# A change to a kernel

A Trainium2 kernel in raw Bass. Each change is traced through the code before it is run; then its result is given, and at the end why.

## The inputs

From the reference program:

~~~python
kernel_name = 'mk_flamingo_gated_d4_seqx_r4_de1ee5'
~~~

The reference program's inputs, by name, type and shape:

~~~text
x: float32 [8, 256, 256]
ctx_1024: float32 [8, 256, 256]
mask_Bx1xSxS2_ik1: int32 [8, 1, 256, 256]
g_xattn: float32 [4]
g_ffn: float32 [4]
L0_ffn_routing_token: float32 [256]
L0_ffn_light_gamma: float32 [256]
L0_ffn_light_w1: float32 [256, 128]
L0_ffn_light_b1: float32 [128]
L0_ffn_light_w2: float32 [128, 256]
L0_ffn_light_b2: float32 [256]
L0_ffn_heavy_gamma: float32 [256]
L0_ffn_heavy_w1: float32 [256, 1024]
L0_ffn_heavy_b1: float32 [1024]
L0_ffn_heavy_w2: float32 [1024, 256]
L0_ffn_heavy_b2: float32 [256]
L1_xattn_Wq: float32 [256, 256]
L1_xattn_bq: float32 [256]
L1_xattn_Wk: float32 [256, 256]
L1_xattn_bk: float32 [256]
L1_xattn_Wv: float32 [256, 256]
L1_xattn_bv: float32 [256]
L1_xattn_Wo: float32 [256, 256]
L1_xattn_bo: float32 [256]
L1_ffn_Wr: float32 [256, 8]
L1_ffn_W1: float32 [8, 256, 1024]
L1_ffn_b1: float32 [8, 1024]
L1_ffn_W2: float32 [8, 1024, 256]
L1_ffn_b2: float32 [8, 256]
L2_xattn_W_q: float32 [256, 256]
L2_xattn_W_k: float32 [256, 256]
L2_xattn_W_v: float32 [256, 256]
L2_xattn_W_o: float32 [256, 256]
L2_xattn_b_o: float32 [256]
L2_ffn_norm_weight: float32 [256]
L2_ffn_gate_w: float32 [8, 256]
L2_ffn_w1: float32 [8, 512, 256]
L2_ffn_b1: float32 [8, 512]
L2_ffn_w2: float32 [8, 256, 512]
L2_ffn_b2: float32 [8, 256]
L3_xattn_Wq: float32 [256, 256]
L3_xattn_bq: float32 [256]
L3_xattn_Wkv: float32 [256, 512]
L3_xattn_bkv: float32 [512]
L3_xattn_Wo: float32 [256, 256]
L3_xattn_bo: float32 [256]
L3_ffn_w1: float32 [1024, 256]
L3_ffn_conv_w: float32 [1024, 1, 3]
L3_ffn_conv_b: float32 [1024]
L3_ffn_w2: float32 [256, 1024]
~~~

## The kernel

This version passes the check below. Parts that the changes do not touch are left out, as marked.

~~~python
from contextlib import ExitStack
import numpy as np
import concourse.bass as bass
from concourse import mybir
F32 = mybir.dt.float32
F32R = mybir.dt.float32r
BF16 = mybir.dt.bfloat16
I32 = mybir.dt.int32
U32 = mybir.dt.uint32
ALU = mybir.AluOpType
ACT = mybir.ActivationFunctionType
AX = mybir.AxisListType
ds = bass.ds
P = 128
B, S, D = 8, 256, 256
# ... lines 16 to 18 left out
KC = D // P
GROUPS = T // 512
# ... lines 21 to 30 left out
SLOTS = 4
# ... lines 32 to 35 left out
NJ = {0: 9, 1: 8, 2: 4}
# ... lines 37 to 42 left out
LATE = (AHEAD, AHEAD + 5, T // P + AHEAD, 2 * T // P + 2, NT)
CUTS = 4
# ... lines 45 to 63 left out
def _columns():
    at = 0
    for name, n in [("gate", 8), ("bq1", 2), ("bk1", 2), ("bq3", 2), ("bk3", 2), ("bv1", 2), ("bv3", 2), ("gamma_l", 2), ("gamma_h", 2),
                    ("b1_0", 9), ("norm_w", 2), ("conv_w", 24), ("conv_b", 8),
                    ("part", 1)]:
# ... lines 69 to 72 left out
def build(nc, io, upto=8):
    ctx = ExitStack()
    with ctx:
        def sb(name, shape, dt=F32, stack=ctx):
            return stack.enter_context(nc.sbuf_tensor(name, shape, dt))
        def sem(name, n=None):
            if n is None:
                return ctx.enter_context(nc.semaphore(name))
            return [ctx.enter_context(nc.semaphore(f"{name}{i}")) for i in range(n)]
# ... lines 82 to 87 left out
        wproj = sb("wproj", [P, 4, KC, D])
        ident = sb("ident", [P, P])
        bar = sb("bar", [P, P], BF16)
        ones = sb("ones", [P, P])
        nm = sb("nm", [P, 2, P])
        cols = sb("cols", [P, NCOL])
        tg = sb("tg", [P, 8])
        st6 = sb("st6", [P, TILES, 6])
        mv = sb("mv", [P, TILES, 2])
        sml = sb("sml", [P, 12, TILES])
        s1 = sb("s1", [P, TILES])
        bob = sb("bob", [P, D])
        wg = sb("wg", [P, KC, EXPERTS])
        gt = sb("gt", [P, 16, TILES])
        eq = sb("eq", [P, 2, TILES, 8])
        picked = sb("picked", [P, TILES, 8], BF16)
        ones_b = sb("ones_b", [P, P], BF16)
        tri_b = sb("tri_b", [P, P], BF16)
        scan = sb("scan", [P, 2, TILES, 8])
        escan = sb("escan", [P, 4, 8])
        posf = sb("posf", [P, 2, TILES])
        pos = sb("pos", [P, 2, TILES], U32)
        tile_e = sb("tile_e", [P, 3, NT])
        table = sb("table", [1, 3, NT], I32)
        upto_e = sb("upto_e", [1, 8], I32)
        gone = sb("gone", [P, 2])
        iotas = sb("iotas", [P, P])
        tri = sb("tri", [P, P])
        zero = sb("zero", [P, 1])
        yo = sb("yo", [P, 2, D])
        q3 = sb("q3", [P, 8])
        ws = ExitStack()
        wslot = sb("wslot", [P, 2, 4096], F32, ws)
        wslots = wslot[:].rearrange("p s n -> p (s n)")
        def col(name, i=0, parts=P):
# ... lines 123 to 139 stand in the diff
            return q_parts[:, g % 2, 1]
        def v_heads(t, n):
            return vpad[:, t:t + n, 0:HEADS * (DH + 1)].rearrange("p t (h d) -> p t h d", d=DH + 1)
        oTs = probs
        at.close()
        ft = ExitStack()
        f0 = ExitStack()
        w0p = sb("w0p", [P, 2, 2, W0 // 2], F32R, f0)
        x0h = sb("x0h", [P, KC, T], F32R, f0)
        x0l = sb("x0l", [P, KC, T], F32R, f0)
        xn0 = sb("xn0", [P, 2, 4, D], F32, f0)
        h0f = sb("h0f", [P, 2, 512], F32, f0)
        h0h = sb("h0h", [P, 3, 512], F32R, f0)
        h0l = sb("h0l", [P, 3, 512], F32R, f0)
        b2b = sb("b2b", [P, 2, D], F32, f0)
        f0.close()
        f3 = ExitStack()
        xn2f = sb("xn2f", [P, 2, 4, D], F32, f3)
        nT = sb("nT", [P, KC, T], BF16, f3)
        bcast = sb("bcast", [P, GROUPS, 512], F32, f3)
        hid = sb("hid", [P, 2, NJ3, 512], F32, f3)
        act3 = sb("act3", [P, 2, NJ3, 512], F32, f3)
        n2 = sb("n2", [P, NJ3, 512], BF16, f3)
        q3g = sb("q3g", [P, 2, 4, 4], F32, f3)
        amx = sb("amx", [P, 512], F32, f3)
        f3.close()
        ws.close()
        fs = ExitStack()
        weights = sb("weights", [P, 3, 2, RING], F32R, fs)
        xn2 = sb("xn2", [P, 2, 4, D], F32, fs)
        rs = ExitStack()
        lgT = sb("lgT", [8, 512], F32, rs)
        rs.close()
        xg = sb("xg", [P, 2, D], F32, fs)
# ... lines 174 to 217 left out
        stage_i = wproj[:].rearrange("p w c n -> p (w c n)").bitcast(I32).rearrange("p (b m n) -> p b m n", b=2, m=2)
# ... lines 219 to 226 left out
        def ctx_at(g):
            return xnT[:, :, g * 512:(g + 1) * 512]
        xt = nc.dram_tensor("x_tokens", (T, D), F32, kind="Internal").ap()
        ys = nc.dram_tensor("ys_sorted", (NT * P, D), F32, kind="Internal").ap()
        parts = nc.dram_tensor("qk_parts", (2, 2, 2 * DH, PAIRS, T), F32, kind="Internal").ap()
        PS = ctx.enter_context(nc.psum_tensor("PS", [P, 8, 512], F32))
# ... lines 233 to 242 left out
        khi_done, klo_done = sem("khi_done"), sem("klo_done")
        qhi_done, qlo_done, v_done = sem("qhi_done"), sem("qlo_done"), sem("v_done")
        k_out, q_out = sem("k_out", 2), sem("q_out", 2)
        stack_in = sem("stack_in", SLOTS)
# ... lines 247 to 255 left out
        lg_mm, lg_done, lgn_mm, route_e = sem("lg_mm"), sem("lg_done"), sem("lgn_mm"), sem("route_e")
        route_v = [None] + sem("route_v", 2)
        w0_in, w0b_in, w_in, wg_in = sem("w0_in"), sem("w0b_in"), sem("w_in", 2), sem("wg_in")
        h_mm, h_done = {0: sem("h0_mm"), 3: sem("h3_mm")}, {0: sem("h0_done"), 3: sem("h3_done")}
        x0l_done, w0_scaled, w0h_done, w0l_done = sem("x0l_done"), sem("w0_scaled"), sem("w0h_done"), sem("w0l_done")
        h0h_done, h0l_done = sem("h0h_done"), sem("h0l_done")
        y_mm, y_done = {0: sem("y0_mm"), 3: sem("y3_mm")}, sem("y_done", LAYERS)
        bias_in, pos_mm, placed, tables = sem("bias_in"), sem("pos_mm"), sem("placed"), sem("tables")
        pre_done, split_hi, split_done, late_in = sem("pre_done"), sem("split_hi"), sem("split_done"), sem("late_in", 3)
        xt_out, hot_done, idx_mm, idx_done, xq_in = sem("xt_out"), sem("hot_done"), sem("idx_mm"), sem("idx_done"), sem("xq_in", 2 + (AHEAD - 2) // 2)
        xg_in, xg_mm, xh_done, xl_done = sem("xg_in", 2), sem("xg_mm"), sem("xh_done"), sem("xl_done")
        e_done, hid_mm, gelu_done = sem("e_done"), sem("hid_mm"), sem("gelu_done")
        ht_mm, hh_done, hl_done = sem("ht_mm"), sem("hh_done"), sem("hl_done")
        tiles_done, yo_done, ys_out, yg_in = sem("tiles_done"), sem("yo_done"), sem("ys_out", 2), sem("yg_in", 8)
        bias_scaled, bias_added = sem("bias_scaled"), sem("bias_added")
        q3_mm, q3_v, q3_p = sem("q3_mm"), sem("q3_v"), sem("q3_p")
        row_mm, bc_done, tap_done, cv_v, cv_done = sem("row_mm"), sem("bc_done"), sem("tap_done"), sem("cv_v"), sem("cv_done")
        diag_done, cv_mm = sem("diag_done"), sem("cv_mm")
        amx_mm, hrow_mm, q3_rows = sem("amx_mm"), sem("hrow_mm"), sem("q3_rows")
        silu_done, n2_done = sem("silu_done"), sem("n2_done")
        out_done = sem("out_done")
        lo_l = [l for l in range(LAYERS) if 2 * l < upto]
        ffn = lambda l: 2 * l + 1 < upto
        def ln_ready(l, u):
            if u == 0:
                return x_in[GROUPS - 1], 16
            if u % 2:
                return xo_done[l], OUT[l]
            return y_done[l - 1], FED[l - 1]
        def xT_bank(u, g):
            if u == 1:
                return (0, 2, 2, 2)[g]
            if u in HALVES:
                return (4, 4, 4, 0)[g]
# ... lines 290 to 295 stand in the diff
            n = GROUPS * l + g
            return out[n % 2], 32 * (n // 2 + 1)
        def rows_of(n, r, g):
            return parts[n][:, DH * r:DH * r + DH].rearrange("h d c t -> (d c) h t")[:, :, g * 512:(g + 1) * 512]
        def hid_bank(p):
            return 6 if p else 1
        def fed(l):
            return (yo_done, NT * l) if l in (1, 2) else (y_done[l], FED[l])
        def added(k):
            return k // 4 * 4 + (1, 3, 2, 4)[k % 4]
        def xn_slot(u, g):
            if u == 1 and g < 2:
                return xn0[:, g]
            if u in (3, 5, 7) and g >= 2:
                return (xn2f if u == 7 else xn2)[:, g - 2]
            return xng[:, g % 2]
        block = ctx.enter_context(nc.Block())
        @block.sync
        def _(sp):
            def load_ctx(g):
                sp.dma_start(ctx_at(g), io["ctxT"][:, g * 512:(g + 1) * 512].rearrange("(c p) t -> p c t", p=P)
                             ).then_inc(ctx_in[g], 16)
            for g in range(GROUPS):
                sp.dma_start(x_res[:, 4 * g:4 * g + 4, :],
                             io["x"][g * 512:(g + 1) * 512, :].rearrange("(t p) d -> p t d", p=P)).then_inc(x_in[g], 16)
                if g == 0:
                    sp.dma_start(ident[:], io["ident"]).then_inc(const_in, 16)
                    sp.dma_start(cols[:], io["cols"]).then_inc(const_in, 16)
                load_ctx(g)
# ... lines 325 to 331 stand in the diff
                sp.wait_ge(qlo_done, GROUPS * l + g + 1)
                for r, part in enumerate((q_hi(g), q_lo(g))):
                    sp.dma_start(rows_of(0, r, g), part.bitcast(F32)).then_inc(q_out[g % 2], 16)
            def load_ternary():
                sp.wait_ge(y_done[2], 24)
                sp.dma_start(wslot[:, 0, 0:2048].rearrange("p (c h) -> p c h", c=KC),
                             io["W1_3"].rearrange("(c p) h -> p c h", p=P)).then_inc(w0_in, 16)
                sp.dma_start(wslot[:, 1, 0:2048].rearrange("p (j d) -> p j d", d=D),
                             io["W2_3"].rearrange("(j p) d -> p j d", p=P)).then_inc(w0_in, 16)
            def load_proj(l):
                sp.wait_ge(xo_done[l - 1], B)
                sp.dma_start(wproj[:], io[f"wproj_{l}"].rearrange("w (c p) n -> p w c n", p=P)
                             ).then_inc(wproj_in, 16)
                sp.dma_start(bob[:], io[f"bo_{l}"]).then_inc(wproj_in, 16)
            for l in lo_l:
                if l in (1, 2):
                    if l == 2:
                        sp.wait_ge(lg_mm, GROUPS + 1)
                    sp.dma_start(wg[:], io[f"wg_{l}"].rearrange("(c p) e -> p c e", p=P)).then_inc(wg_in, 16)
                if l == 0:
                    def load_mask(b):
                        for m, name in enumerate(("mask", "maskT")):
                            sp.dma_start(stage_i[:, b % 2, m].rearrange("p (a n) -> p a n", a=2),
                                         io[name][b * S:(b + 1) * S, :].rearrange("(a p) n -> p a n", p=P)
                                         ).then_inc(mask_in[b % 2], 16)
                    for b in range(2):
                        load_mask(b)
                if l == 0:
                    def load_v(g):
                        sp.dma_start(v_in[:, 4 * g:4 * g + 4, :],
                                     io["ctx"][g * 512:(g + 1) * 512, :].rearrange("(t p) d -> p t d", p=P)).then_inc(x_in[g], 16)
                    for g in range(GROUPS):
                        if g == 2:
                            load_v(0)
# ... lines 366 to 373 left out
                elif l == 1:
# ... lines 375 to 389 left out
                if l == 0:
                    w1 = wslots[:, 0:KC * NJ[0] * P].rearrange("p (c h) -> p c h", c=KC)
                    w2 = wslots[:, KC * NJ[0] * P:W0].rearrange("p (j d) -> p j d", d=D)
                    for k, n in enumerate(W0_STEPS):
# ... lines 394 to 438 left out
                        store_tile(i - 3, (i - 3) % 2)
                    load_proj(l + 1)
                    for i in range(NT - 3, NT):
                        store_tile(i, i % 2)
            if upto == 8:
                for g in range(GROUPS):
                    sp.wait_ge(y_done[3], 4 * (g + 1))
                    sp.dma_start(io["out"].rearrange("(t p) d -> p t d", p=P)[:, 4 * g:4 * g + 4, :],
                                 x_res[:, 4 * g:4 * g + 4, :]).then_inc(out_done, 16)
                sp.wait_ge(out_done, 16 * GROUPS)
            else:
                if upto % 2:
                    sp.wait_ge(xo_done[upto // 2], OUT[upto // 2])
                else:
                    sp.wait_ge(*ln_ready(upto // 2, upto))
                sp.dma_start(io["out"].rearrange("(t p) d -> p t d", p=P), x_res[:]).then_inc(out_done, 16)
                sp.wait_ge(out_done, 16)
        @block.gpsimd
        def _(pool):
            nc.gpsimd.memset(zero[:], 0.0).then_inc(padded, 1)
            def pad_v():
                nc.gpsimd.memset(v_heads(0, TILES)[:, :, :, DH:DH + 1], 1.0).then_inc(padded, 1)
                nc.gpsimd.memset(vpad[:, :, HEADS * (DH + 1):], 0.0).then_inc(padded, 1)
            pad_v()
            def load_expert(l, e):
                slot, h = e % 2, NJ[l] * P
                nc.gpsimd.dma_start(w_raw(e)[:, 0:KC * h].rearrange("p (c h) -> p c h", c=KC),
                                    io[f"W1_{l}"][e * D:(e + 1) * D, :].rearrange("(c p) h -> p c h", p=P)
                                    ).then_inc(w_in[slot], 16)
                nc.gpsimd.dma_start(w_raw(e)[:, KC * h:2 * KC * h].rearrange("p (j d) -> p j d", d=D),
                                    io[f"W2_{l}"][e * h:(e + 1) * h, :].rearrange("(j p) d -> p j d", p=P)
                                    ).then_inc(w_in[slot], 16)
            def load_stack(l, b, at):
# ... lines 472 to 478 stand in the diff
                    nc.gpsimd.dma_start(stack[MAXROW:MAXROW + 65:64, b % SLOTS, 1].rearrange("p c n -> p (c n)"),
                                        io["ones_rows"]).then_inc(stack_in[b % SLOTS], 16)
                pool.wait_ge(*stored((q_out, k_out)[of], l, b // 2))
                rows = lambda r, n: stack[64 * h + DH * r:64 * h + DH * (r + n), b % SLOTS, of]
                part = parts[of, h][:, :, b * S:(b + 1) * S]
                first, both = (0, 1) if of else (2, 0)
                nc.gpsimd.dma_start(rows(first, 1), part[0:DH]).then_inc(stack_in[b % SLOTS], 16)
                nc.gpsimd.dma_start(rows(both, 2), part).then_inc(stack_in[b % SLOTS], 16)
            def scale_bo(l):
                pool.wait_ge(wproj_in, PROJ_IN[l])
                pool.wait_ge(gates, 1)
                nc.gpsimd.tensor_scalar(bob[:], bob[:], tg[:, l:l + 1], None, ALU.mult).then_inc(bias_scaled, 1)
            def add_bo(l, b):
                if b == 0:
                    pool.wait_ge(bias_scaled, 2 + l)
                    pool.wait_ge(xn_ready, GROUPS * (2 * l + 1))
                x = x_res[:, 2 * b:2 * b + 2, :]
                nc.gpsimd.tensor_tensor(x, x, bob[:].unsqueeze(1).broadcast_to([P, 2, D]), ALU.add).then_inc(bias_added, 1)
            def scale_w1(c):
                if c == 0:
                    pool.wait_ge(w0_in, 64)
                w1 = wslots[:, 0:KC * NJ[0] * P].rearrange("p (c h) -> p c h", c=KC)
                nc.gpsimd.tensor_scalar(w1[:, c, 0:P], w1[:, c, 0:P], col("gamma_l", c), None, ALU.mult).then_inc(w0_scaled, 1)
                nc.gpsimd.tensor_scalar(w1[:, c, P:], w1[:, c, P:], col("gamma_h", c), None, ALU.mult).then_inc(w0_scaled, 1)
            def lows(half, q):
                n = W0 // 2 // W0_CUTS
                at = slice(q * n, (q + 1) * n)
                pool.wait_ge(w0h_done, W0_CUTS * half + q + 1)
                pool.wait_ge(sc_mm, 2 * PAIRS * (6 + half))
                nc.gpsimd.tensor_tensor(w0p[:, half, 1, at], wslots[:, half * W0 // 2 + q * n:half * W0 // 2 + (q + 1) * n],
                                        w0p[:, half, 0, at].bitcast(F32), ALU.subtract).then_inc(w0l_done, 1)
            def put_rows(l, n):
                j, c, b = QUADS * l + n, 2 * n % PAIRS, 2 * n // PAIRS
                pool.wait_ge(mt_done, j + 1)
                nc.gpsimd.dma_start(stack[MAXROW:MAXROW + 65:64, b % SLOTS, 0, c:c + 2, :].rearrange("p c n -> p (c n)"),
                                    mt[:, j % 4, :]).then_inc(row_in[j % 4], 16)
            for l in lo_l:
# ... lines 516 to 561 left out
                if l == 3 and ffn(3):
                    pool.wait_ge(o_done, QUADS * 4)
                    for j, c in enumerate(CONV_PE):
                        for tap in range(3):
                            nc.gpsimd.tensor_scalar(diag(j, tap), ident[:], col("conv_w", tap * NJ3 + c), None, ALU.mult
# ... lines 567 to 582 left out
                if l in (1, 2) and ffn(l):
# ... lines 584 to 586 left out
                    def split(e):
                        slot, late, pieces = e % 2, range(LATE[e - 1], LATE[e]) if e < 5 else (), 2 * CUTS
# ... lines 589 to 593 left out
                        for q in range(CUTS):
                            at = slice(q * n // CUTS, (q + 1) * n // CUTS)
                            w, wh, wl = w_raw(e)[:, at], w_hi(e)[:, at], w_lo(e)[:, at]
                            if q == 0:
                                pool.wait_ge(w_in[slot], 32 * (EXPERTS // 2 * (l - 1) + e // 2 + 1))
# ... lines 599 to 603 left out
                            ins = nc.gpsimd.tensor_tensor(wl, w, wh.bitcast(F32), ALU.subtract)
# ... lines 605 to 618 left out
                    def normalise(g):
                        u, xn = 2 * l + 1, xn_slot(2 * l + 1, g)
                        for t in range(4):
                            at = 4 * g + t
                            ins = nc.gpsimd.tensor_scalar(xn[:, t, :], x_res[:, at, :], mv[:, at, 0:1],
                                                          sml[:, 8 if l == 1 else 11, at:at + 1], ALU.subtract, ALU.mult)
# ... lines 625 to 648 left out
                        split(e)
                    pool.wait_ge(split_done, EXPERTS * l)
                    pool.wait_ge(placed, l)
                    for p in range(2):
                        pool.wait_ge(ys_out[p], 16 * ((NT + 1 - p) // 2) * l)
                    for k in range(FED[l]):
                        if k >= 8:
                            pool.wait_ge(y_done[l], added(k - 8))
                        nc.gpsimd.indirect_dma_start(yg[:, k, :], None, ys,
                                                     bass.IndirectOffsetOnAxis(pos[:, k % 2, k // 2:k // 2 + 1], 0)
                                                     ).then_inc(yg_in[k % 8], 16)
        @block.tensor
        def _(pe):
            pe.wait_ge(const_in, 32)
            def transposes(u, g):
                if u in HALVES:
                    pe.wait_ge(xo_done[u // 2], 2 * g + 2)
                else:
                    pe.wait_ge(xn_ready, GROUPS * u + g + 1)
                at = xT_bank(u, g)
                if u in (4, 6) and g == 1:
                    pe.wait_ge(klo_done, GROUPS * (u // 2 + 1))
                same = [n for n in range(g) if xT_bank(u, n) == at]
                if same:
                    pe.wait_ge(*((x0l_done, same[-1] + 1) if u == 1 else (xT_done, GROUPS * (u - 1) + same[-1] + 1)))
                for c in range(KC):
                    for t in range(4):
                        x = x_res[:, 4 * g + t] if u in HALVES else xn_slot(u, g)[:, t]
                        mm = pe.transpose(PS[:, at + c, t * P:(t + 1) * P], x[:, c * P:(c + 1) * P], ident[:])
                mm.then_inc(xT_mm, 1)
            def keys_values(l, g):
                p = g % 2
                pe.wait_ge(ctx_in[g], 16 * (l + 1))
# ... lines 682 to 692 stand in the diff
                    pe.wait_ge(v_done, GROUPS * l + g)
                for t in range(4):
                    for kc in range(KC):
                        mm = pe.matmul(PS[:, 4 + t // 2, (t % 2) * D:(t % 2 + 1) * D],
                                       ctx_at(g)[:, kc, t * P:(t + 1) * P], wproj[:, 2, kc, :],
                                       start=(kc == 0), stop=(kc == KC - 1))
                mm.then_inc(v_mm, 1)
            def queries(l, g):
                pe.wait_ge(xT_done, GROUPS * (2 * l - 1) + g + 1)
                if l == 1 and g + 1 < GROUPS:
                    transposes(2 * l, g + 1)
# ... lines 704 to 709 stand in the diff
                        pe.wait_ge(qlo_done, GROUPS * l + same[-1] + 1)
                for oc in range(KC):
                    for kc in range(KC):
                        mm = pe.matmul(PS[:, at + oc, :], wproj[:, 0, kc, oc * P:(oc + 1) * P],
                                       xnT[:, kc, ds(g * 512, 512)], start=(kc == 0), stop=(kc == KC - 1))
                mm.then_inc(q_mm, 1)
            def project(l):
                if l == 0:
                    for g in range(GROUPS):
                        transposes(0, g)
                    pe.wait_ge(consts, 3)
                    return
                if l == 1:
                    for g in range(GROUPS):
                        if g == GROUPS - 1:
                            transposes(2, 0)
                        keys_values(l, g)
                    for g in range(GROUPS):
                        queries(l, g)
                else:
                    u = 2 * l
                    keys_values(l, 0)
                    keys_values(l, 1)
                    keys_values(l, 2)
                    transposes(u, 0)
                    keys_values(l, 3)
                    queries(l, 0)
                    transposes(u, 1)
                    transposes(u, 2)
                    queries(l, 1)
                    queries(l, 2)
                    transposes(u, 3)
                    queries(l, 3)
            def attend(l):
                for n in range(QUADS + BACK):
                    k = n - KEY
                    for m in range(2):
# ... lines 747 to 758 left out
                        elif 0 <= n - TIMES_V < QUADS:
                            times_v(l, n - TIMES_V)
            def scores_nat(l, t):
                s, b, c = STEPS * l + t, t // PAIRS, t % PAIRS
                if t == 0:
                    pe.wait_ge(qlo_done, GROUPS * (l + 1))
                    pe.wait_ge(klo_done, GROUPS * (l + 1))
                    if l:
                        pe.wait_ge(v_done, GROUPS * (l + 1))
                if c == 0:
                    loads = sum(x % SLOTS == b % SLOTS for x in range(B)) * l + b // SLOTS + 1
                    pe.wait_ge(stack_in[b % SLOTS], 128 * loads + 16 * (l + 1))
                if s:
                    pe.wait_ge(max_done, 2 * s - 1)
                q, kk = stack[:, b % SLOTS, 0, c], stack[:, b % SLOTS, 1, c]
# ... lines 774 to 789 left out
            def scores_key(l, t):
# ... lines 791 to 795 left out
                q, kk = stack[:, b % SLOTS, 0, c], stack[:, b % SLOTS, 1, c]
# ... lines 797 to 838 left out
            def out_transposes(l, b):
# ... lines 840 to 843 left out
                for kc in range(KC):
                    for qt in range(2):
                        mm = pe.transpose(PS[:, p, kc * 256 + qt * P:kc * 256 + (qt + 1) * P],
                                          onat[:, 2 * b + qt, kc * P:(kc + 1) * P], ident[:])
                mm.then_inc(oTr_mm, 1)
            def out_project(l, b):
# ... lines 850 to 853 left out
                for qt in range(2):
                    o = PS[:, 2 + p, qt * D:(qt + 1) * D]
                    for kc in range(KC):
                        mm = pe.matmul(o, oTs[:, p, kc * 256 + qt * P:kc * 256 + (qt + 1) * P], wproj[:, 3, kc, :],
                                       start=(kc == 0), stop=(kc == KC - 1))
                mm.then_inc(wo_mm, 1)
            def router_means(l):
# ... lines 861 to 864 left out
                for kc in range(KC):
                    mm = pe.matmul(PS[:, 7, 0:EXPERTS], ones[:], wg[:, kc, :], start=(kc == 0), stop=(kc == KC - 1))
                mm.then_inc(lg_mm, 1)
            def router(l, g):
# ... lines 869 to 874 left out
                for kc in range(KC):
                    mm = pe.matmul(PS[0:8, 7, :], wg[:, kc, :], xrT[:, g, kc, :], start=(kc == 0), stop=(kc == KC - 1))
# ... lines 877 to 884 left out
            w1_of = lambda part: w0p[:, 0, part].rearrange("p (c h) -> p c h", c=KC)
            w2_of = lambda part: w0p[:, 1, part].rearrange("p (j d) -> p j d", d=D)
# ... lines 887 to 919 left out
            def feed():
# ... lines 921 to 924 left out
                for at, (n, j) in enumerate(todo):
# ... lines 926 to 1029 left out
            def quantised():
                def chunk(g, *cs):
                    for c in cs if g < GROUPS else ():
# ... lines 1033 to 1037 left out
                        for kc in range(KC):
                            mm = pe.matmul(PS[:, 4 + q % 2, :], w1q[:, kc, c * P:(c + 1) * P],
                                           nT[:, kc, g * 512:(g + 1) * 512], start=(kc == 0), stop=(kc == KC - 1))
# ... lines 1041 to 1119 left out
                    continue
                if l:
                    pe.wait_ge(xo_done[l], B)
                if l == 3:
                    pe.wait_ge(q3_rows, 1)
                    for g in range(GROUPS):
                        to_rows(4 + g, lambda t: s1[:, 4 * g + t:4 * g + t + 1]).then_inc(row_mm, 1)
                for g in range(2 if l == 0 else GROUPS):
                    transposes(u, g)
                if l == 0:
                    feed()
                else:
                    quantised()
        @block.scalar
        def _(act):
            act.wait_ge(const_in, 32)
            nc.scalar.activation(tg[:], cols[:, COLS["gate"][0]:COLS["gate"][0] + 8], ACT.Tanh).then_inc(gates, 1)
            def roots(u):
                act.wait_ge(ln_v[u], 2)
                nc.scalar.activation(sml[:, 1, :], sml[:, 0, :], ACT.Sqrt).then_inc(ln_a, 1)
            def half_roots(u, h):
                at, k = slice(8 * h, 8 * h + 8), HALF[u] * h
                if u == 5:
                    act.wait_ge(ln_v[u], k + 3)
                    nc.scalar.activation(sml[:, 1:8:6, at], sml[:, 0:7:6, at], ACT.Sqrt).then_inc(ln_a, 1)
                else:
                    act.wait_ge(ln_v[u], k + 2)
                    nc.scalar.activation(sml[:, 1, at], sml[:, 0, at], ACT.Sqrt).then_inc(ln_a, 1)
            def group_roots(u, g):
                act.wait_ge(ln_v[u], 8 * g + 2)
                nc.scalar.activation(sml[:, 1, 4 * g:4 * g + 4], sml[:, 0, 4 * g:4 * g + 4], ACT.Sqrt).then_inc(ln_a, 1)
            def keys(l, g):
                if l:
# ... lines 1153 to 1162 stand in the diff
                act.wait_ge(v_mm, GROUPS * (l - 1) + g + 1)
                for t in range(2):
                    ins = nc.scalar.activation(v_heads(4 * g + 2 * t, 2)[:, :, :, 0:DH],
                                               PS[:, 4 + t, :].rearrange("p (t h d) -> p t h d", t=2, d=DH), ACT.Identity)
                ins.then_inc(v_done, 1)
            def normed(u, g):
                act.wait_ge(ln_v[u], 8 * g + 8)
                if g >= 2:
                    act.wait_ge(xT_mm, GROUPS * u + g - 1)
                for t in range(4):
                    at = 4 * g + t
                    ins = nc.scalar.activation(xn_slot(u, g)[:, t, :], x_res[:, at, :], ACT.Identity,
                                               scale=sml[:, 8, at:at + 1], bias=sml[:, 9, at:at + 1])
                ins.then_inc(xn_ready, 1)
            def features(l, g):
                at = ds(g * 512, 512)
                act.wait_ge(xT_mm, GROUPS * 2 * l + g + 1)
                if l == 0 and g >= 2:
                    act.wait_ge(*stored(q_out, l, g - 2))
                for c in range(KC):
                    ins = nc.scalar.activation(xnT[:, c, at] if l else q_hi(g)[:, c], PS[:, xT_bank(2 * l, g) + c, :], ACT.Identity)
                ins.then_inc(xT_done if l else qhi_done, 1)
            def queries(l, g):
                act.wait_ge(q_mm, GROUPS * (l - 1) + g + 1)
                act.wait_ge(*stored(q_out, l, g - 2))
                for oc in range(KC):
                    ins = nc.scalar.activation(q_hi(g)[:, oc], PS[:, q_bank(l, g) + oc, :], ACT.Identity,
                                               bias=col(f"bq{l}", oc) if l != 2 else 0.0)
                ins.then_inc(qhi_done, 1)
            def project(l):
                if l == 0:
                    group_roots(0, 0)
                    keys(0, 0)
                    for g in range(GROUPS):
# ... lines 1197 to 1256 left out
            def light_normed(t):
                if t == 0:
                    act.wait_ge(ln_v[1], LIGHT)
                    for g in (2, 3):
                        act.wait_ge(*stored(q_out, 0, g))
# ... lines 1262 to 1295 left out
            def take_oT(l, b):
# ... lines 1297 to 1300 left out
                for kc in range(KC):
                    at = slice(kc * 256, (kc + 1) * 256)
                    ins = nc.scalar.activation(oTs[:, b % 2, at], PS[:, b % 2, at], ACT.Identity,
                                               bias=col(f"bv{l}", kc) if l != 2 else 0.0)
                ins.then_inc(oTr_done, 1)
            def split_high(l, e, q):
                n, slot = 2 * KC * NJ[l] * P // CUTS, e % 2
                at = slice(q * n, (q + 1) * n)
                if q == 0:
                    act.wait_ge(w_in[slot], 32 * (EXPERTS // 2 * (l - 1) + 1))
# ... lines 1311 to 1331 left out
            def feed():
                nj = NJ[0]
                for q in range(GROUPS * nj):
# ... lines 1335 to 1339 left out
                    nc.scalar.activation(h0f[:, q % 2, :], PS[:, 4 + q % 4, :], ACT.Gelu, bias=col("b1_0", q % nj)
# ... lines 1341 to 1345 left out
            def sparse(l):
                nh = NJ[l] // 4
                n0, h0 = NT * (l - 1), NT * (NJ[1] // 4) * (l - 1)
                def a(i, p):
# ... lines 1350 to 1353 left out
                    else:
                        for c in range(KC):
                            ins = nc.scalar.activation(xh[:, p, c], PS[:, 0, c * P:(c + 1) * P], ACT.Identity,
                                                       scale=col("norm_w", c))
# ... lines 1358 to 1398 left out
            def quantised():
                def middle(g, c):
                    act.wait_ge(h_done[3], NJ3 * g + c + 1)
                    nc.scalar.activation(act3[:, g % 2, c, :], hid[:, g % 2, c, :], ACT.Identity,
                                         scale=col("conv_w", NJ3 + c), bias=col("conv_b", c)).then_inc(tap_done, 1)
                def silu(g, *cs):
                    for c in cs:
                        a = act3[:, g % 2, c, :]
                        if c in CONV_PE:
                            m = len(CONV_PE) * g + CONV_PE.index(c)
                            act.wait_ge(cv_mm, m + 1)
                            nc.scalar.activation(a, PS[:, 6 + m % 2, :], ACT.Silu, bias=col("conv_b", c)).then_inc(silu_done, 1)
# ... lines 1411 to 1442 left out
            for l in lo_l:
# ... lines 1444 to 1463 left out
                elif l == 3:
                    for w, of in enumerate((w1q, w2q)):
# ... lines 1466 to 1484 left out
                elif l == 3:
# ... lines 1486 to 1489 left out
                elif l < 3:
# ... lines 1491 to 1498 left out
        def _(dve):
# ... lines 1500 to 1586 left out
            def x0_low(g):
                dve.wait_ge(xT_done, g + 1)
                at = slice(g * 512, (g + 1) * 512)
                nc.vector.tensor_tensor(x0l[:, :, at], PS[:, xT_bank(1, g):xT_bank(1, g) + 2, :], x0h[:, :, at].bitcast(F32), ALU.subtract
# ... lines 1591 to 1616 left out
            def normed(u, g):
                xn = xn_slot(u, g)
                for t in range(4):
# ... lines 1620 to 1622 left out
                        y = y.rearrange("p (h d r) -> p r h d", h=2, d=DH)
                        x = x.rearrange("p (r h d) -> p r h d", h=2, d=DH)
                    ins = nc.vector.tensor_scalar(y, x, mv[:, at, 0:1],
                                                  sml[:, 9 if u == 1 else 8, at:at + 1], ALU.subtract, ALU.mult)
                return xn, ins
            def layernorm(l, u, g):
                if u % 2 == 0 and g >= 2:
                    dve.wait_ge(xT_mm, GROUPS * u + g - 1)
                xn, ins = normed(u, g)
                ins.then_inc(xn_ready, 1)
            def layernorm_quantised(u):
                q = lambda n: sml[:, n, :]
                k = 1
                def then(ins):
                    nonlocal k
                    k += 1
                    ins.then_inc(ln_x, 1)
                    dve.wait_ge(ln_x, k)
                n = roots_before(u) + 1
                xns = [xn_slot(u, g) for g in range(GROUPS)]
                for g in range(GROUPS):
                    dve.wait_ge(ln_a, n + g + 1)
                    ins = nc.vector.tensor_reduce(sml[:, 6, 4 * g:4 * g + 4], xns[g], AX.X, ALU.max,
                                                  apply_absolute_value=True)
                then(ins)
                then(nc.vector.tensor_scalar(q(7), q(6), 1e-5, 1.0 / 127.0, ALU.max, ALU.mult))
                then(nc.vector.reciprocal(q(10), q(7)))
                nc.vector.tensor_scalar(s1[:], q(7), q3[:, 2:3], None, ALU.mult).then_inc(q3_rows, 1)
                for g in range(GROUPS):
                    xn = xns[g]
                    for t in range(4):
                        ins = nc.vector.tensor_scalar(xn[:, t, :], xn[:, t, :], sml[:, 10, 4 * g + t:4 * g + t + 1], MAGIC,
                                                      ALU.mult, ALU.add)
                    then(ins)
# ... lines 1657 to 1667 stand in the diff
                if l or g >= 2:
                    dve.wait_ge(*stored(q_out, l, g - 2))
                if l == 0:
                    nc.vector.tensor_tensor(q_lo(g), PS[:, 2 * g:2 * g + 2, :], q_hi(g).bitcast(F32), ALU.subtract
                                            ).then_inc(qlo_done, 1)
                    return
                for oc in range(KC):
                    ins = nc.vector.scalar_tensor_tensor(
                        q_lo(g)[:, oc], PS[:, q_bank(l, g) + oc, :], col(f"bq{l}", oc) if l != 2 else 0.0,
                        q_hi(g)[:, oc].bitcast(F32), ALU.add, ALU.subtract)
                ins.then_inc(qlo_done, 1)
            def project(l):
                if l == 0:
                    for g in range(GROUPS + 2):
                        if g < GROUPS:
                            dve.wait_ge(x_in[g], 16)
                            for t in range(4 * g, 4 * g + 4):
                                stats(0, t)
                        if 1 <= g <= GROUPS:
                            group_scales(0, g - 1)
                            layernorm(0, 0, g - 1)
                        if g < GROUPS:
                            group_variances(0, g)
                        if 1 <= g <= GROUPS:
# ... lines 1692 to 1698 stand in the diff
                            nc.vector.tensor_copy(bar[:], ident[:]).then_inc(consts, 1)
                        if g >= 2:
                            queries(0, g - 2)
                    dve.wait_ge(consts, 3)
                    dve.wait_ge(gates, 1)
                elif l == 1:
                    scales(l, 2 * l)
                    layernorm(l, 2 * l, 0)
                    layernorm(l, 2 * l, 1)
                    for g in range(GROUPS):
                        keys_low(l, g)
                    for g in range(GROUPS):
                        if g + 2 < GROUPS:
                            layernorm(l, 2 * l, g + 2)
                        queries(l, g)
            def maximum(l, t, h):
                s = STEPS * l + t
                j = s // 2
                dve.wait_ge(nat_mm, 2 * s + h + 1)
                if h == 0 and t % 2 == 0 and j >= 2:
                    dve.wait_ge(maxT_mm, j - 1)
                at = 4 * h + 2 * (t % 2)
                if l == 0:
                    b = t // PAIRS
                    if t % PAIRS == 0:
                        dve.wait_ge(mask_done, b + 1)
                    for qt in range(2):
                        row = slice(qt * S, (qt + 1) * S)
                        ps = PS[:, (2 * t + h) % 3, row]
                        ins = nc.vector.tensor_tensor_reduce(ps, ps, mask_b[:, b, 0, row], -1.0, -MASKED * 4, ALU.add, ALU.min,
                                                             nm[:, j % 2, at + qt:at + qt + 1])
                    ins.then_inc(max_done, 1)
                    return
                nc.vector.tensor_reduce(nm[:, j % 2, at:at + 2], PS[:, (2 * t + h) % 3, :].rearrange("p (q n) -> p q n", q=2),
# ... lines 1733 to 1769 left out
            def centre(l):
                dve.wait_ge(lg_mm, (GROUPS + 1) * (l - 1) + 1)
                for kc in range(KC):
                    ins = nc.vector.scalar_tensor_tensor(wg[:, kc, :], PS[:, 7, 0:EXPERTS], -1.0 / D, wg[:, kc, :], ALU.mult, ALU.add)
                    if l == 1 or kc == KC - 1:
                        ins.then_inc(route_v[l], 1)
            def add_out(l, more):
                if l == 2 and ffn(l):
                    dve.wait_ge(wg_in, 32)
                    for kc in range(KC):
                        ins = nc.vector.tensor_scalar(wg[:, kc, :], wg[:, kc, :], col("norm_w", kc), None, ALU.mult)
# ... lines 1781 to 1805 left out
            def split_low(l, e, q):
# ... lines 1807 to 1809 left out
                ins = nc.vector.tensor_tensor(w_lo(e)[:, at], w_raw(e)[:, at], w_hi(e)[:, at].bitcast(F32), ALU.subtract)
# ... lines 1811 to 1853 left out
            def route(l):
# ... lines 1855 to 1875 left out
                then(nc.vector.tensor_tensor(gt[:, 2, :], mx8[:, :, 1], mx8[:, :, 0], ALU.subtract))
                then(nc.vector.tensor_tensor(gt[:, 2, :], gt[:, 2, :], sml[:, 8 if l == 1 else 11, :], ALU.mult))
                assert k == ROUTE
            def plan(l):
# ... lines 1880 to 1909 left out
                then(tt(escan[:, 2, :], upto, escan[:, 3, :], ALU.subtract))
# ... lines 1911 to 1928 left out
                ts(ids[:, :, 0:AHEAD], in_tile, col("part"), None, ALU.mult)
# ... lines 1930 to 1961 left out
            def plan_late(l):
# ... lines 1963 to 1974 left out
                ts(ids_late[:, :, 0:rest], ids_late[:, :, 0:rest], col("part"), None, ALU.mult).then_inc(hot_done, 1)
# ... lines 1976 to 1979 left out
            def sparse(l):
# ... lines 1981 to 1983 left out
                def a(i, p):
                    dve.wait_ge(xh_done, n0 + i + 1)
                    for c in range(KC):
                        ps, h, o = PS[:, 0, c * P:(c + 1) * P], xh[:, p, c].bitcast(F32), xl[:, p, c]
                        if l == 1:
                            ins = nc.vector.tensor_tensor(o, ps, h, ALU.subtract)
                        else:
                            ins = nc.vector.scalar_tensor_tensor(o, ps, col("norm_w", c), h, ALU.mult, ALU.subtract)
# ... lines 1992 to 1997 left out
                def d(i):
                    for h in range(nh):
                        dve.wait_ge(hh_done, h0 + nh * i + h + 1)
                        at = slice(4 * h, 4 * h + 4)
                        nc.vector.tensor_tensor(hl[:, at].rearrange("p j t -> p (j t)"), PS[:, 3 + h, :],
                                                hh[:, at].rearrange("p j t -> p (j t)").bitcast(F32), ALU.subtract
# ... lines 2004 to 2056 left out
            def feed():
                for n in range(GROUPS):
                    for j in range(NJ[0]):
# ... lines 2060 to 2065 left out
                        nc.vector.tensor_tensor(h0l[:, q % 3, :], h0f[:, q % 2, :], h0h[:, q % 3, :].bitcast(F32), ALU.subtract
# ... lines 2067 to 2085 left out
            def quantised():
# ... lines 2087 to 2097 left out
                def taps(g, *cs):
# ... lines 2099 to 2101 left out
                    for c in cs:
# ... lines 2103 to 2105 left out
                        nc.vector.scalar_tensor_tensor(y[:, :, 1:S], h[:, :, 0:S - 1], col("conv_w", c), y[:, :, 1:S],
                                                       ALU.mult, ALU.add).then_inc(cv_v, 1)
                    for c in cs:
# ... lines 2109 to 2111 left out
                        nc.vector.scalar_tensor_tensor(y[:, :, 0:S - 1], h[:, :, 1:S], col("conv_w", 2 * NJ3 + c),
# ... lines 2113 to 2165 left out
            for l in lo_l:
# ... lines 2167 to 2182 left out
                elif l == 3:
# ... lines 2184 to 2190 left out
                elif l < 3:
# ... lines 2192 to 2199 left out
def layout(a):
# ... lines 2201 to 2207 left out
    proj = lambda wq, wk, wv, wo: c(np.stack([wq[:, by_row], wk[by_row][:, by_row], wv[by_row], wo]))
# ... lines 2209 to 2215 left out
        np.arange(P, dtype=np.float32).reshape(P, 1),
# ... lines 2217 to 2220 left out
    out.update({
# ... lines 2222 to 2231 left out
        "b2_0": rows(np.stack([a["L0_ffn_light_b2"], a["L0_ffn_heavy_b2"]]), P),
# ... lines 2233 to 2252 left out
~~~

## The check

Each version is built for the chip and then run in the instruction-level simulator with its race detector on. The run must end, and the outputs must be finite and agree with the reference within bounds. A version can fail by a data race, a semaphore race, a deadlock, NaN or inf, wrong values, a read of memory that it has not written, or a refusal by the build. The simulator fills memory that was never written with NaN and refuses most reads of bytes that still belong to an earlier tile.

## Change 1, to the kernel above

~~~diff
--- before.py
+++ after.py
@@ -123,17 +123,19 @@
             return cols[0:parts, COLS[name][0] + i:COLS[name][0] + i + 1]
         at = ExitStack()
         stack = sb("stack", [P, SLOTS, 2, PAIRS, S], F32R, at)
-        k_parts = stack[:, SLOTS - 1].rearrange("p q c n -> p (q c n)").rearrange("p (r h c n) -> p r h c n", r=2, h=2, c=KC)
+        staged = lambda slot: stack[:, slot].rearrange("p q c n -> p (q c n)").rearrange("p (r h c n) -> p r h c n", r=2, h=2, c=KC)
         q_parts = sb("q_parts", [P, 2, 2, KC, 512], F32R, at)
         vpad = sb("vpad", [P, TILES, HEADS * (DH + 1) + 16], F32, at)
         mt = sb("mt", [8, 4, P], F32R, at)
         probs = sb("probs", [P, 4, 512], F32, at)
         pvs = sb("pvs", [P, 2, 256], F32, at)
         rc = sb("rc", [P, 2, 2, 4], F32, at)
-        def k_hi(g):
-            return k_parts[:, g % 2, 0]
-        def k_lo(g):
-            return k_parts[:, g % 2, 1]
+        def k_place(l, g):
+            return staged(SLOTS - 1 - (g // 2 if l else 0))[:, g % 2]
+        def k_hi(l, g):
+            return k_place(l, g)[:, 0]
+        def k_lo(l, g):
+            return k_place(l, g)[:, 1]
         def q_lo(g):
             return q_parts[:, g % 2, 0]
         def q_hi(g):
@@ -290,6 +292,8 @@
             return 2 * g if u == 0 else 2 * (g % 2) if u != 2 else 0
         def logits_bank(g):
             return (6, 6, 2, 3)[g]
+        def k_bank(l, g):
+            return 6 if l > 1 and g % 2 else 2
         def q_bank(l, g):
             return 4 if g % 2 else 6
         def stored(out, l, g):
@@ -325,7 +329,7 @@
             def store_k(l, g):
                 sp.wait_ge(khi_done, GROUPS * l + g + 1)
                 sp.wait_ge(klo_done, GROUPS * l + g + 1)
-                for r, part in enumerate((k_hi(g), k_lo(g))):
+                for r, part in enumerate((k_hi(l, g), k_lo(l, g))):
                     sp.dma_start(rows_of(1, r, g), part.bitcast(F32)).then_inc(k_out[g % 2], 16)
             def store_q(l, g):
                 sp.wait_ge(qhi_done, GROUPS * l + g + 1)
@@ -472,7 +476,7 @@
                 of, h = (1, 0)[at // 2], at % 2
                 if at == 0 and b >= SLOTS:
                     pool.wait_ge(sc_mm, 2 * STEPS * l + 2 * PAIRS * (b - SLOTS + 1))
-                if at == 0 and b == SLOTS - 1:
+                if at == 0 and b == SLOTS - (2 if l else 1):
                     for g in range(GROUPS):
                         pool.wait_ge(*stored(k_out, l, g))
                 if at == 0 and b < SLOTS:
@@ -682,11 +686,11 @@
                 if g == 0:
                     pe.wait_ge(*fed(l - 1))
                     pe.wait_ge(wproj_in, PROJ_IN[l])
-                else:
-                    pe.wait_ge(klo_done, GROUPS * l + g)
+                elif g >= 2 or l == 1:
+                    pe.wait_ge(klo_done, GROUPS * l + g - (l > 1))
                 for oc in range(KC):
                     for kc in range(KC):
-                        mm = pe.matmul(PS[:, 2 + oc, :], wproj[:, 1, kc, oc * P:(oc + 1) * P], ctx_at(g)[:, kc, :],
+                        mm = pe.matmul(PS[:, k_bank(l, g) + oc, :], wproj[:, 1, kc, oc * P:(oc + 1) * P], ctx_at(g)[:, kc, :],
                                        start=(kc == 0), stop=(kc == KC - 1))
                 mm.then_inc(k_mm, 1)
                 if g:
@@ -704,6 +708,8 @@
                 at = q_bank(l, g)
                 if at == 4:
                     pe.wait_ge(v_done, GROUPS * (l + 1))
+                elif l > 1:
+                    pe.wait_ge(klo_done, GROUPS * (l + 1))
                 if g:
                     same = [n for n in range(g) if q_bank(l, n) == at]
                     if same:
@@ -1153,10 +1159,12 @@
                     act.wait_ge(k_mm, GROUPS * (l - 1) + g + 1)
                 else:
                     act.wait_ge(ctx_in[g], 16)
-                if g >= 2 or l:
+                if l:
+                    act.wait_ge(*stored(k_out, l - 1, GROUPS - 2 + g % 2))
+                elif g >= 2:
                     act.wait_ge(*stored(k_out, l, g - 2))
                 for oc in range(KC):
-                    ins = nc.scalar.activation(k_hi(g)[:, oc], PS[:, 2 + oc, :] if l else ctx_at(g)[:, oc, :],
+                    ins = nc.scalar.activation(k_hi(l, g)[:, oc], PS[:, k_bank(l, g) + oc, :] if l else ctx_at(g)[:, oc, :],
                                                ACT.Identity, bias=col(f"bk{l}", oc) if l in (1, 3) else 0.0)
                 ins.then_inc(khi_done, 1)
             def values(l, g):
@@ -1657,11 +1665,10 @@
                     nc.vector.tensor_scalar(xn, xn, MAGIC + 127.0, -MAGIC, ALU.min, ALU.add).then_inc(xn_ready, 1)
             def keys_low(l, g):
                 dve.wait_ge(khi_done, GROUPS * l + g + 1)
-                dve.wait_ge(*stored(k_out, l, g - 2))
                 for oc in range(KC):
                     ins = nc.vector.scalar_tensor_tensor(
-                        k_lo(g)[:, oc], PS[:, 2 + oc, :], col(f"bk{l}", oc) if l != 2 else 0.0,
-                        k_hi(g)[:, oc].bitcast(F32), ALU.add, ALU.subtract)
+                        k_lo(l, g)[:, oc], PS[:, k_bank(l, g) + oc, :], col(f"bk{l}", oc) if l != 2 else 0.0,
+                        k_hi(l, g)[:, oc].bitcast(F32), ALU.add, ALU.subtract)
                 ins.then_inc(klo_done, 1)
             def queries(l, g):
                 dve.wait_ge(qhi_done, GROUPS * l + g + 1)
@@ -1692,7 +1699,7 @@
                             dve.wait_ge(khi_done, g)
                             if g >= 3:
                                 dve.wait_ge(*stored(k_out, 0, g - 3))
-                            nc.vector.tensor_tensor(k_lo(g - 1), ctx_at(g - 1), k_hi(g - 1).bitcast(F32), ALU.subtract
+                            nc.vector.tensor_tensor(k_lo(0, g - 1), ctx_at(g - 1), k_hi(0, g - 1).bitcast(F32), ALU.subtract
                                                     ).then_inc(klo_done, 1)
                         if g == GROUPS + 1:
                             dve.wait_ge(const_in, 32)
~~~

### Trace

1. The hunks in order.
 - Staging: `k_parts` (a view of stack slot 3) becomes `staged(slot)`. `k_place(l, g)` picks slot 3 for layer 0 and for groups 0 and 1, and slot 2 for groups 2 and 3 when `l >= 1`; half `g % 2`.
 - `k_bank(l, g)`: banks 6 and 7 for odd g when `l > 1`, else 2 and 3.
 - SP `store_k`: sources renamed; semaphore still `k_out[g % 2]`.
 - Pool `load_stack`: the wait for all key stores moves from b = 3 to b = 2 when `l >= 1`.
 - PE `keys_values`: the `klo_done` wait is loosened for `l > 1`; output goes to `k_bank`.
 - PE `queries`: a `klo_done` wait is added for q bank 6 when `l > 1`.
 - ACT `keys`: for `l >= 1` the `k_out` wait becomes `stored(k_out, l - 1, GROUPS - 2 + g % 2)`.
 - DVE `keys_low`: the `k_out` wait is removed; operands renamed.
 - DVE layer 0 call: `k_lo(0, g - 1)`, `k_hi(0, g - 1)`.

2. Shapes. T = 8·256 = 2048 and GROUPS = 4. One staging half is h=2, KC=2, 512 columns in h, c, n terms: 2·2·512 = 2048 words. Two halves are 4096 words, 16 KiB, which is one slot `[2, PAIRS, S]` if PAIRS = 8. The old view used the same factors, so the size is unchanged. `staged(...)[:, g % 2]` leaves `[P, 2, KC, 512]`, and `[:, 0]` leaves `[P, KC, 512]`, as before. No new allocation is made.

3. Does slot 2 hold anything live when group 2 is staged? The stack follows `wslot` (2·4096·4 = 32 KiB), so slot 2 covers bytes 64 to 80 KiB from the base and slot 3 covers 80 to 96 KiB. After layer 0 that region is the tail of `w0p` and part of `x0h`. After layers 1 and 2 it is `weights`: an expert of layer 1 needs 2·KC·1024 = 4096 words, so if RING is at least 4096, `weights` spans at least 96 KiB. ACT writes follow `k_mm`, whose first matmul waits `pe.wait_ge(*fed(l - 1))`: all FFN outputs for layer 0, all NT `yo_done` counts otherwise. Those outputs come after the matmuls that read these weights. RING itself stands in left-out lines; the printed facts show no clash.

4. Is slot 2 refilled too soon? Pool at b = 2 loops `for g in range(GROUPS): pool.wait_ge(*stored(k_out, l, g))`. For l = 1 the last values are `k_out[0] >= 32·(6//2+1) = 128` and `k_out[1] >= 128`. Each semaphore gets two DMAs of 16 for each of four groups over layers 0 and 1: 8·16 = 128. Only the full totals pass, so every store from slots 2 and 3 has finished reading. Slot 3 at b = 3 comes later on the same queue. Closed.

5. PSUM for l = 2. g=0 uses banks 2,3; g=1 uses 6,7; g=2 uses 2,3 after `klo_done >= 8+2-1 = 9` (group 0 drained); g=3 uses 6,7 after `klo_done >= 10` (group 1 drained). `keys_low` reads after `khi_done`, so ACT's read is drained too. Query group 0 then uses bank 6 after `klo_done >= 12`. Transposes of group 1 into bank 2 already wait for 12. Group 1's lack of a klo wait is covered by the g = 0 wait on `fed(1)`. No bank conflict appears.

6. Can the added query wait block? PE has issued `keys_values(l, 3)` before `queries(l, 0)`, and `klo_done` = 12 needs only `keys_low(3)`. The DVE order for l > 1 is left out; nothing printed makes `keys_low(3)` depend on query 0. For l = 1 the branch does not apply.

7. The staging reuse against the preceding layer. ACT at l = 1, g = 0 waits `stored(k_out, 0, 2)`: n = 2, `k_out[0] >= 64`; g = 1 waits `k_out[1] >= 64`. These are the whole layer-0 totals. g = 2 and 3 repeat the same values. Overwriting is thereby safe, and `k_lo` is covered because DVE waits for `khi_done`, which ACT raises after that wait.

8. What did the removed waits also do? Formerly ACT at l = 1, g = 2 waited `stored(k_out, 1, 0)`, that is `k_out[0] >= 32·(4//2+1) = 96`. Group 2's store follows `khi_done >= 7`, so it could not be issued until both stores of group 0 had landed. That chain kept `k_out[0]` to one group in flight. The new wait asks only for 64.

9. Is another chain left between group 0's stores and group 2's? `store_k(1, 2)` waits `khi_done >= 7` and `klo_done >= 7`. `khi_done` 7 needs `k_mm`, which needs `klo_done >= 6` in PE, and the ACT wait at 64. `keys_low` now waits only for `khi_done`. None waits for a layer-1 store. Both groups are issued from SP, but the Trainium skill's DMA page says completion is not FIFO per issuing engine and that two DMAs in flight on one semaphore can fill each other's count. SP's call order for these stores is left out, but its queue order alone would not give completion order.

10. Who waits on an intermediate value? `load_stack` has `pool.wait_ge(*stored((q_out, k_out)[of], l, b // 2))` with `of = 1` at the first two positions. For b = 0, l = 1 this is `k_out[0] >= 96`. From 64, the increments are hi(0) +16, lo(0) +16, hi(2) +16, lo(2) +16, all able to be in flight. 96 is met by hi(0)+lo(0), but equally by partial completions of group 0 with those of group 2. The following DMA reads `part = parts[of, h][:, :, b * S:(b + 1) * S]`, group 0's DRAM rows, which may not have landed. b = 2 waits `k_out[1] >= 96` for group 1, with group 3 possibly in flight, although the full-total wait of step 4 precedes it.

11. Does step 4's full wait cover b = 0? It runs only at `b == SLOTS - 2`, i.e. b = 2, after b = 0 and 1 have been loaded. The loop's own wait for g = 0 at 96 is likewise ambiguous, though its later waits repair that for slot reuse. The b = 0 wait stays open. In layer 0 ACT still waits `stored(k_out, l, g - 2)`, so the fault begins at layer 1.

12. Weighing. Space, shapes, PSUM rotation and slot reuse close. The fault is the loss of serialisation on `k_out[0]`: from layer 1 on, Pool's wait for group 0's key rows can be met by group 2's store increments. A detector would be expected to report the ambiguous wait itself as a semaphore race; the stale read of `qk_parts` is its consequence. The remaining doubt is whether a left-out SP wait separates the stores. The forecast is a semaphore race at the layer-1 key stores.

Verdict before the run: it fails with a semaphore race (chance of passing: 17 in 100).

### Result

The version failed with a semaphore race.

~~~text
SemaphoreRace: SP (I-159) increments semaphore 136:k_out0 from 96 to 112 and is not ordered after Pool (I-832)'s wait for it >= 96, which can be met by SP (I-151) (incremented it to 80), SP (I-152) (incremented it to 96) and also by SP (I-152) (incremented it to 96) and this update: on hardware the wait may pass after either.
~~~

## Trying a fix

Steps 8 to 10 found this fault: at layer 1 `k_out[0]` goes from 64 to 80 and 96 by SP I-151 and I-152, group 0's two stores, while I-159, a store of group 2, can add its 16 before Pool I-832's wait for 96 has passed. The repair can order group 2's increments after group 0's.

~~~diff
--- before.py
+++ after.py
@@ -330,4 +330,6 @@
                 sp.wait_ge(khi_done, GROUPS * l + g + 1)
                 sp.wait_ge(klo_done, GROUPS * l + g + 1)
+                if l and g >= 2:
+                    sp.wait_ge(*stored(k_out, l, g - 2))
                 for r, part in enumerate((k_hi(l, g), k_lo(l, g))):
                     sp.dma_start(rows_of(1, r, g), part.bitcast(F32)).then_inc(k_out[g % 2], 16)
~~~

SP issues group 2's stores only after `k_out[0]` has reached 96 from group 0 alone, and groups 1 and 3 likewise. Pool's wait is then unambiguous, while ACT and DVE still stage groups 2 and 3 without waiting for those stores. Semaphores and space are unchanged. A deadlock needs SP to reach group 2 before issuing group 0, which is unlikely. The left-out uses of slot 2 and of banks 6 and 7 in later layers could still hide a fault. Chance of passing: 83 in 100.

The patched version passed the check.

The run confirms that SP's wait before the stores of groups 2 and 3 removes the race and that nothing deadlocks in the simulator; the patched version was not run on a chip. The patch cures the fault. It gives up the overlap of group 2's stores with group 0's, and of group 3's with group 1's, and holds SP's later DMAs behind the wait. The staging in two slots stays.

## Why change 1 failed

The deciding rule is in the Trainium skill's DMA page: two DMAs in flight on one semaphore can fill each other's count. Before the change, `stored(k_out, l, g - 2)` in ACT `keys` and in DVE `keys_low` held back `khi_done` and `klo_done`, and so the later group's stores, until the earlier group's had landed. A chip could let Pool read `qk_parts` rows not yet landed (not run).

The trace in hindsight. The forecast of a semaphore race at the layer-1 key stores was right, and steps 8 to 10 decided it; their values hold when recounted.

The message settles step 12's doubt: no left-out SP wait separates the stores. Step 3 rested on a guess about RING, and step 6 on the left-out DVE order for `l > 1`. Both lie in code that the patched version shares, and it passed in the simulator. The ambiguous g = 0 wait of step 11 has the same cause, and the SP wait removes it too.

To carry over. When a buffer gets more places and its reuse waits are loosened, check whether those waits also kept a later DMA on the same semaphore from starting before an earlier one's full count, and list every intermediate value still waited for.
